# A change to a kernel

A Trainium2 kernel in raw Bass. Each change is traced through the code before it is run; then its result is given, and at the end why.

## The inputs

From the reference program:

~~~python
kernel_name = 'mk_hybrid_d1_jaxref_r8_01a65c'
~~~

The reference program's inputs, by name, type and shape:

~~~text
L0_attn_a_x: float32 [2, 2048, 128]
L0_attn_b_qkv_w: float32 [128, 384]
L0_attn_b_c1: float32 []
L0_attn_b_c2: float32 []
L0_attn_b_conv1_w: float32 [4, 1, 3]
L0_attn_b_gn_g: float32 [4]
L0_attn_b_gn_b: float32 [4]
L0_attn_b_conv2_w: float32 [1, 4, 3]
L0_attn_b_conv2_b: float32 [1]
L0_attn_b_ch_w1: float32 [128, 32]
L0_attn_b_ch_b1: float32 [32]
L0_attn_b_ch_w2: float32 [32, 128]
L0_attn_b_ch_b2: float32 [128]
L0_attn_b_proj_w: float32 [128, 128]
L0_attn_b_proj_b: float32 [128]
L0_ffn_wqkv: float32 [2, 128, 1536]
L0_ffn_q_scale: float32 [2, 64]
L0_ffn_k_scale: float32 [2, 64]
L0_ffn_wo: float32 [2, 512, 128]
L0_ffn_ln_g: float32 [2, 128]
L0_ffn_ln_b: float32 [2, 128]
L0_ffn_w1: float32 [2, 128, 682]
L0_ffn_b1: float32 [2, 682]
L0_ffn_w2: float32 [2, 341, 128]
L0_ffn_b2: float32 [2, 128]
~~~

## The kernel

This version passes the check below. Parts that the changes do not touch are left out, as marked.

~~~python
from collections import namedtuple
from contextlib import ExitStack
import numpy as np
import concourse.bass as bass
from concourse import mybir
F32 = mybir.dt.float32
BF16 = mybir.dt.bfloat16
F32R = mybir.dt.float32r
ALU = mybir.AluOpType
ACT = mybir.ActivationFunctionType
AX = mybir.AxisListType
NB, N, D = 2, 2048, 128
NT = N // 128
NH, DH, W = 8, 64, 64
HID = 341
CW = [114, 114, 113]
C0 = [0, 114, 228]
CH = 512
NCH = NB * N // CH
NTT = NB * NT
EPS = 1e-5
NEG = -1e30
# ... lines 23 to 29 stand in the diff
    def __init__(self, e):
        self.e = e
        self.stood = {}
    def wait_ge(self, sem, value):
        if value > 0 and self.stood.get(id(sem), 0) < value:
            self.stood[id(sem)] = value
            self.e.wait_ge(sem, value)
def build(nc, a, out):
    ctx = ExitStack()
    with ctx:
        def sb(name, shape, dt=F32):
            return ctx.enter_context(nc.sbuf_tensor(name, shape, dt))
        sem_names = (
            "ld_cst ld_x0 ld_x1 ld_x2 ld_x3 ld_mk ld_small ld_ffw ld_attw ld_w2 s_out "
            "end_pe end_act end_dve end_pool "
# ... lines 45 to 55 stand in the diff
        yT = sb("yT", [128, NB, N])
        HH = sb("HH", [128, NB, N], F32R)
        HL = sb("HL", [128, NB, N], F32R)
        wqh = sb("wqh", [128, 2, 3 * NH * DH], F32R)
        wql = sb("wql", [128, 2, 3 * NH * DH], F32R)
# ... lines 61 to 68 stand in the diff
        cw2 = sb("cw2", [32, D])
        cst = sb("cst", [128, 7, 128])
        cenr = sb("cenr", [128, 128], F32R)
        mk = sb("mk", [128, 2, 512], BF16)
        eye = sb("eye", [128, 512], BF16)
        idb = sb("idb", [128, 128], BF16)
        qks = sb("qks", [128, 2, 2, DH])
        b1c = sb("b1c", [114, 2, 6])
        b1r = sb("b1r", [114, 2, 6])
        vec = sb("vec", [128, 64])
        cstv = sb("cstv", [128, 8])
# ... lines 80 to 82 left out
        PS = ctx.enter_context(nc.psum_tensor("PS", [128, 8, 512], F32))
        counter = [0]
        def arena(scope, shape, dt=F32, parts=128):
            counter[0] += 1
            t = scope.enter_context(nc.sbuf_tensor(f"t{counter[0]}", [parts] + list(shape), dt))
            return t[tuple(slice(None) for _ in range(len(shape) + 1))]
        x_scope = ExitStack()
        with x_scope:
            x1 = x_scope.enter_context(nc.sbuf_tensor("x1", [128, NB, N], F32))
# ... lines 92 to 95 left out
            with ExitStack() as sc:
                BS = Names(ntok=arena(sc, [NT, 128]), nf=[arena(sc, [128]) for _ in range(3)],
                           nh=[arena(sc, [128], F32R) for _ in range(3)], nl=[arena(sc, [128], F32R) for _ in range(3)],
                           E=[arena(sc, [1024]) for _ in range(2)], Eh=[arena(sc, [N], F32R) for _ in range(3)],
                           El=[arena(sc, [N], F32R) for _ in range(3)], zz=arena(sc, [12]), stage=arena(sc, [1536]))
            with ExitStack() as sc:
                TT = NB * NT
                BW = Names(st=arena(sc, [5, NB * NT]), dd=[arena(sc, [4, 128]) for _ in range(3)],
                           d2=[arena(sc, [4, 128]) for _ in range(3)], dm=[arena(sc, [2, 128]) for _ in range(3)],
                           ysum=arena(sc, [NCH]), w=arena(sc, [16, NB * NT]),
                           h4=arena(sc, [4, NB * NT]), h5=arena(sc, [4, NB * NT]), h6=arena(sc, [4, NB * NT]),
                           h7=arena(sc, [4, NB * NT]), sm=arena(sc, [32]), wvT=arena(sc, [128]),
                           wpc=[arena(sc, [128]) for _ in range(2)], Mf=[arena(sc, [128]) for _ in range(2)],
                           Mh=[arena(sc, [128], F32R) for _ in range(2)], Ml=[arena(sc, [128], F32R) for _ in range(2)],
                           P=[arena(sc, [CH]) for _ in range(NCH)])
            with ExitStack() as sc:
                BO = Names(ob=[arena(sc, [4, 128]) for _ in range(8)])
            with ExitStack() as sc:
                BL = Names(sq=arena(sc, [NH * 2, DH]), qn=arena(sc, [NH * 2, DH]),
                           ta=[arena(sc, [NH * 2, DH]) for _ in range(2)], qh=arena(sc, [2 * NH * DH], BF16), ql=arena(sc, [2 * NH * DH], BF16),
                           tc=arena(sc, [NH * 2, DH]),
                           ss=arena(sc, [2, 32]), H=arena(sc, [2, 4, RQ * 128 + 64], BF16),
                           L=arena(sc, [2, 4, RQ * 128 + 64], BF16), mx=[arena(sc, [8], BF16) for _ in range(2)],
                           va=[arena(sc, [NH, DH + 1]) for _ in range(2)], vs=[arena(sc, [NH, DH + 1]) for _ in range(2)],
# ... lines 120 to 126 stand in the diff
            with ExitStack() as over:
                over.enter_context(nc.sbuf_tensor("under", [128, UNDER], F32))
                with ExitStack() as sc:
                    BR = Names(w1=arena(sc, [2, 2 * HID]), w1g=arena(sc, [2, 2 * HID]),
                               tb=[arena(sc, [4 * DH]) for _ in range(2)])
                with ExitStack() as sc:
                    BV = Names(wce=arena(sc, [258]), wceh=arena(sc, [258], F32R), wcel=arena(sc, [258], F32R))
                with ExitStack() as sc:
                    BF = Names(sq=arena(sc, [CH]), nf=arena(sc, [CH]),
                               gl=[arena(sc, [CH]) for _ in range(3)])
        def chunk(t, c):
            return t[:, c // 4, (c % 4) * CH:(c % 4 + 1) * CH]
# ... lines 139 to 165 left out
        def others_ended(e, stage):
            for s in (S.end_pe, S.end_act, S.end_dve, S.end_pool):
                e.wait_ge(s, stage)
        def halves(e, o, ah, al, bh, bl, more=False, stop=True):
            e.matmul(o, ah, bh, start=not more, stop=False, skip_group_check=True)
            e.matmul(o, ah, bl, start=False, stop=False, skip_group_check=True)
            return e.matmul(o, al, bh, start=False, stop=stop, skip_group_check=True)
        def load_sp(e):
# ... lines 174 to 176 left out
                e.e.dma_start(B0.xtok[:, 8 * i:8 * i + 8, :], xd[:, 8 * i:8 * i + 8, :]).then_inc(s, 16)
            e.e.dma_start(B0.mkf, a["c_mask"]).then_inc(S.ld_mk, 16)
            for i, n in enumerate(("L0_ffn_q_scale", "L0_ffn_k_scale")):
                e.e.dma_start(qks[:, :, i, :],
                              a[n].rearrange("(o l) d -> o l d", o=1).to_broadcast([128, 2, DH])).then_inc(S.ld_small, 16)
            for dst, src in small:
# ... lines 183 to 188 stand in the diff
                    e.wait_ge((S.ld_x0, S.ld_x1, S.ld_x2, S.ld_x3)[g // 2], 16)
                    e.wait_ge(S.in_x, g - 2 + 1)
                    for j in range(4):
                        mm = e.e.transpose(PS[:, g % 2, j * 128:(j + 1) * 128], B0.xtok[:, 4 * g + j, :], ident)
                    mm.then_inc(S.in_tr, 1)
            def norm(part):
# ... lines 195 to 219 left out
        def load_pool(e):
            plain_pool(e, x1, 0)
            for c in range(NCH):
                e.wait_ge(S.ln_hi, c + 1)
                e.e.tensor_tensor(chunk(HL, c), chunk(yT, c), chunk(HH, c).bitcast(F32), ALU.subtract).then_inc(S.ln_lo, 1)
# ... lines 225 to 262 left out
        def plain_act(e, src, k, part=range(0, NCH, 2)):
            for c in part:
                e.e.copy(chunk(HH, c), chunk(src, c)).then_inc(S.pl_hi, 1)
        def plain_dve(e, src, k, part):
            for c in part:
                e.e.tensor_copy(chunk(HH, c), chunk(src, c)).then_inc(S.pl_hi_dve, 1)
                e.wait_ge(S.pl_hi_dve, 4 * k + c // 2 + 1)
                e.e.tensor_tensor(chunk(HL, c), chunk(src, c), chunk(HH, c).bitcast(F32),
                                  ALU.subtract).then_inc(S.pl_lo_dve, 1)
        def plain_pool(e, src, k, part=range(0, NCH, 2)):
            for c in part:
# ... lines 274 to 276 left out
                e.e.tensor_tensor(chunk(HL, c), chunk(src, c), chunk(HH, c).bitcast(F32),
                                  ALU.subtract).then_inc(S.pl_lo_pool, 1)
        def layernorm_pe(e, k, B, ready, part=range(NCH + 2), banks=APART):
# ... lines 280 to 295 left out
        def layernorm_act(e, k, B, part=range(NCH + 2), banks=APART):
            for c in part:
                if c < NCH:
# ... lines 299 to 302 left out
                    e.e.activation(B.sq[c % 3], PS[:, banks.cen(c), :], ACT.Square).then_inc(S.ln_sq, 1)
                if 2 <= c < NCH + 2:
# ... lines 305 to 308 left out
                    e.e.activation(B.rs[(c - 2) % 3], PS[:, banks.var(c - 2), :], ACT.Ln, bias=eps_ap).then_inc(S.ln_ln, 1)
                    e.wait_ge(S.ln_ln, n + 1)
                    e.e.activation(B.rs[(c - 2) % 3], B.rs[(c - 2) % 3], ACT.Exp, scale=-0.5).then_inc(S.ln_rs, 1)
        def layernorm_dve(e, k, B, part=range(NCH), banks=APART, twice=False):
            for c in part:
                e.wait_ge(S.ln_rs, NCH * k + c + 1)
                e.e.tensor_tensor(chunk(yT, c), PS[:, banks.cen(c), :], B.rs[c % 3], ALU.mult).then_inc(S.ln_put, 1)
                if twice:
                    e.wait_ge(S.ln_put, NCH * k + c + 1)
                    e.e.tensor_copy(chunk(HH, c), chunk(yT, c)).then_inc(S.ln_hi, 1)
# ... lines 319 to 336 left out
        def normed_pool(e, k, twice):
            plain_pool(e, x1, k)
            for c in range(NCH):
                e.wait_ge(S.ln_hi, NCH * twice + c + 1)
                e.e.tensor_tensor(chunk(HL, c), chunk(yT, c), chunk(HH, c).bitcast(F32),
                                  ALU.subtract).then_inc(S.ln_lo, 1)
        def self_attention_sp(e, stage):
# ... lines 344 to 359 left out
                store_turn(NT * l + NT - 1)
            for l in range(2):
                e.wait_ge(S.w_lo, l)
                e.e.dma_start(BS.stage, a["L0_ffn_wqkv"][l]).then_inc(S.ld_attw, 16)
                e.e.dma_start(wo[:, l, :, :], a["L0_ffn_wo"][l].rearrange("(c p) d -> p c d", p=128)).then_inc(S.ld_attw, 16)
# ... lines 365 to 378 stand in the diff
                for g in range(4):
                    e.wait_ge(S.sa_out, 4 * b)
                    for j in range(4):
                        t = 4 * g + j
                        mm = e.e.transpose(PS[:, 4 + g, j * 128:(j + 1) * 128], yT[:, b, t * 128:(t + 1) * 128], ident)
                    mm.then_inc(S.sa_tr, 1)
            for b in range(NB):
                for m in range(NT + 2):
                    if m == 1:
                        rows(b)
                    for h in range(2):
                        if m < NT:
# ... lines 391 to 393 left out
                            for j in range(2):
                                ms = slice(m * 128, (m + 1) * 128)
                                ns = slice((2 * h + j) * 512, (2 * h + j + 1) * 512)
                                mm = halves(e.e, PS[:, 2 * h + j, :], HH[:, b, ms], HL[:, b, ms], HH[:, b, ns], HL[:, b, ns])
                            mm.then_inc(S.sa_sc, 1)
                        if m >= 2:
# ... lines 400 to 405 left out
                            for j in (2 * h, 2 * h + 1):
# ... lines 407 to 410 left out
                                mm = e.e.matmul(o, BS.nl[k], BS.Eh[k][:, js], start=False, stop=(q == NT - 1))
                            if h == 1:
                                mm.then_inc(S.sa_pv, 1)
            pe_end(e)
        def self_attention_act(e, stage):
            others_ended(e, stage)
            for t in range(NTT):
                m = t % NT
                for h in range(2):
# ... lines 420 to 423 left out
                    e.e.activation(BS.E[h], PS[:, 2 * h:2 * h + 2, :].rearrange("p a b -> p (a b)"), ACT.Exp,
                                   bias=cstv[:, 1:2],
                                   accum_out=BS.zz[:, 2 * (m % 3) + h:2 * (m % 3) + h + 1]).then_inc(S.sa_ex, 1)
                    e.wait_ge(S.sa_ex, i + 1)
                    e.wait_ge(S.sa_pv, t - 3 + 1)
                    e.e.copy(BS.Eh[m % 3][:, h * 1024:(h + 1) * 1024], BS.E[h]).then_inc(S.sa_hi, 1)
                if t == NT + 8:
                    e.wait_ge(S.sa_out, 4)
                    plain_act(e, x1, 1, (0, 2))
                if t in (4, 12):
# ... lines 434 to 444 stand in the diff
            for b in range(NB):
                for g in range(4):
                    e.wait_ge(S.sa_tr, 4 * b + g + 1)
                    e.e.tensor_copy(BS.ntok[:, 4 * g:4 * g + 4, :].rearrange("p a b -> p (a b)"),
                                    PS[:, 4 + g, :]).then_inc(S.sa_tok, 1)
                for m in range(NT):
# ... lines 451 to 453 left out
                    for h in range(2):
                        hs = slice(h * 1024, (h + 1) * 1024)
                        e.wait_ge(S.sa_hi, 2 * t + h + 1)
                        e.wait_ge(S.sa_pv, t - 3 + 1)
                        e.e.tensor_tensor(BS.El[q][:, hs], BS.E[h], BS.Eh[q][:, hs].bitcast(F32),
                                          ALU.subtract).then_inc(S.sa_lo, 1)
                    zz = BS.zz
# ... lines 461 to 467 left out
                    e.e.tensor_scalar(BS.nf[q], BS.ntok[:, m, :], zz[:, 9 + q:10 + q], None, ALU.mult).then_inc(S.sa_z, 1)
                    e.wait_ge(S.sa_z, 4 * t + 3)
                    e.wait_ge(S.sa_pv, t - 3 + 1)
                    e.e.tensor_copy(BS.nh[q], BS.nf[q]).then_inc(S.sa_z, 1)
                    e.wait_ge(S.sa_z, 4 * t + 4)
                    e.e.tensor_tensor(BS.nl[q], BS.nf[q], BS.nh[q].bitcast(F32), ALU.subtract).then_inc(S.sa_n, 1)
# ... lines 474 to 478 left out
        def self_attention_pool(e, stage):
            others_ended(e, stage)
# ... lines 481 to 488 left out
            for l in range(2):
                e.wait_ge(S.w_hi, l + 1)
                e.e.tensor_tensor(wql[:, l, :], BS.stage, wqh[:, l, :].bitcast(F32), ALU.subtract).then_inc(S.w_lo, 1)
            e.wait_ge(S.ld_small, 16 * (len(small) + 2))
            e.wait_ge(S.ld_ffw, 16 * 2)
            for l in range(2):
# ... lines 495 to 505 stand in the diff
            return i // NTT, i % NTT // NT, i % NT
        NP = NC + 1
        def cols(p):
            return slice(0, CH) if p < NC - 1 else slice((p - NC + 1) * CH // 2, (p - NC + 2) * CH // 2)
        def wide(p):
            return slice(0, CH) if p < NC - 1 else slice(0, CH // 2)
# ... lines 512 to 530 stand in the diff
        def layer_of(p):
            return min(p // NCH, 1)
        def fed_shifts(u, p):
            return 16 * ((2 * NP + 4) * u + 2 * (p + 1) + min(p, NC - 1) // 4 + 1)
        STEPS = TS + 4
        def evicted(u, C, i):
            return (3 * NC - 4) * u + 3 * C + i + 1
# ... lines 538 to 541 left out
        def layers_sp(e, stage, u, k):
            others_ended(e, stage)
            hi = lambda i: TS * u + i
            def shifted(ys, C, sem):
                b, n0 = C % NCH // 4, C % 4 * CH
                e.e.dma_start(ys[0:64, :], yT[0:64, b, n0:n0 + CH]).then_inc(sem, 16)
                if n0:
                    e.e.dma_start(ys[64:128, :], yT[64:128, b, n0 - 1:n0 + CH - 1]).then_inc(sem, 16)
                else:
                    e.e.dma_start(ys[64:128, 0:1], cstv[64:128, 2:3]).then_inc(sem, 16)
                    e.e.dma_start(ys[64:128, 1:CH], yT[64:128, b, 0:CH - 1]).then_inc(sem, 16)
            def shift_for_attention(C):
                e.wait_ge(S.sl_lo, NC * u + C)
                if C >= NCH:
                    e.wait_ge(S.ff_out, NP * u + C - NCH + 1)
# ... lines 557 to 559 left out
            def shift_half(p):
                h = p - NC + 1
                n0 = 3 * CH + h * CH // 2
                e.wait_ge(S.sl_lo, NC * u + NC)
                e.wait_ge(S.la_out, hi(TS - 4 + 2 * h + 1) + 1)
                e.e.dma_start(BL.ysl[0:64, cols(p)], yT[0:64, 1, n0:n0 + CH // 2]).then_inc(S.ys_f, 16)
                e.e.dma_start(BL.ysl[64:128, cols(p)], yT[64:128, 1, n0 - 1:n0 + CH // 2 - 1]).then_inc(S.ys_f, 16)
            def shift_for_feed_forward(C):
                e.wait_ge(S.ff_nf, NP * u + C)
# ... lines 569 to 627 left out
        def layers_pe(e, stage, u, k):
# ... lines 629 to 634 left out
            def first_weights():
                e.wait_ge(S.ln_put, NCH * k + NCH)
                e.wait_ge(S.w_g, 2)
                e.wait_ge(S.ld_small, 16 * (len(small) + 2))
                for l in range(2):
                    for x in range(2):
                        e.e.matmul(PS[:, 4 + 2 * l + x, 0:HID], cen, BR.w1g[:, l, HID * x:HID * x + HID], start=True,
                                   stop=True).then_inc(S.w_c, 1)
                for l in range(2):
                    for i in range(6):
                        s0, wd = HID * (i // 3) + C0[i % 3], CW[i % 3]
                        mm = e.e.matmul(PS[0:wd, 3, 6 * l + i:6 * l + i + 1], BR.w1[:, l, s0:s0 + wd],
                                        vec[:, 2 + l:3 + l], start=True, stop=True)
                mm.then_inc(S.w_bm, 1)
            def project(i):
# ... lines 650 to 652 left out
                e.wait_ge(S.sl_lo, NC * u + i // 4 + 1)
                e.wait_ge(S.la_qn, hi(i))
                for x in range(2):
                    xs = slice(x * 512, (x + 1) * 512)
                    mm = halves(e.e, PS[:, x, :], h, hl, wqh[:, l, xs], wql[:, l, xs])
                mm.then_inc(S.la_pj, 1)
            def values(i):
# ... lines 660 to 664 left out
                e.wait_ge(S.w_1l, 4)
                halves(e.e, PS[:, 4, :], h, hl, wqh[:, l, 1024:1536], wql[:, l, 1024:1536]).then_inc(S.la_v, 1)
            def maxima(i):
# ... lines 668 to 671 left out
                e.wait_ge(S.w_bb, 1)
# ... lines 673 to 676 left out
                for c in range(4):
                    for w in range(2):
                        for s in range(2):
                            mm = e.e.matmul(PS[rows[w], 2 + s, 128 * c:128 * c + 128],
# ... lines 681 to 683 left out
                mm.then_inc(S.la_mx, 1)
# ... lines 685 to 705 left out
            def take_off_maxima(i):
                e.wait_ge(S.la_mr, hi(i) + 1)
                for s in range(2):
                    for c in range(4):
                        mm = e.e.matmul(PS[:, 4 + s, 128 * c:128 * c + 128],
                                        BL.mx[i % 2][:, 4 * s + c:4 * s + c + 1].to_broadcast([128, 128]), idb[:, :],
                                        start=False, stop=True, skip_group_check=True)
                mm.then_inc(S.la_s, 1)
            def gather(i):
# ... lines 715 to 721 left out
                for h in range(NH):
                    for w in range(2):
                        V = (BL.vs if w == 0 else BL.va)[i % 2]
                        qs = slice(128 * (h // 2) + 64 * w, 128 * (h // 2) + 64 * w + 64)
                        mm = e.e.matmul(PS[rows[w], 6 + h // 4, 65 * (h % 4):65 * (h % 4) + 65], BL.PT[i % 2][:, h % 2, qs],
                                        V[:, h, :], start=True, stop=True, skip_group_check=True)
                mm.then_inc(S.la_d, 1)
            def turn_result(i):
                e.wait_ge(S.la_ot, hi(i) + 1)
                o = BL.o.rearrange("p b h d -> p (b h d)")
                for j in range(4):
                    mm = e.e.transpose(PS[:, 7, j * 128:(j + 1) * 128], o[:, j * 128:(j + 1) * 128], ident)
                mm.then_inc(S.la_ox, 1)
            def project_out(i):
# ... lines 736 to 739 left out
                if chunk_at(i + 4, 9) is not None:
                    e.wait_ge(S.ff_sq, NP * u + chunk_at(i + 4, 9) + 1)
                for j in range(4):
                    mm = e.e.matmul(PS[:, 5, 0:128], wo[:, l, j, :], BL.ot[:, j, :], start=(j == 0), stop=(j == 3))
                mm.then_inc(S.la_po, 1)
            def fed_banks_free(s):
                if chunk_at(s, 11) is not None:
                    e.wait_ge(S.ff_ev, evicted(u, chunk_at(s, 11), 1))
                if chunk_at(s, 12) is not None:
                    e.wait_ge(S.ff_ev, evicted(u, chunk_at(s, 12), 2))
                if chunk_at(s, 16) is not None:
                    e.wait_ge(S.ff_out, NP * u + chunk_at(s, 16) + 1)
                if chunk_at(s, 13) is not None:
                    e.wait_ge(S.ff_hf, 3 * (NP * u + chunk_at(s, 13)) + 2)
                if chunk_at(s, 14) is not None:
                    e.wait_ge(S.ff_hf, 3 * (NP * u + chunk_at(s, 14)) + 3)
                if chunk_at(s, 10) is not None:
                    e.wait_ge(S.ff_nf, NP * u + chunk_at(s, 10) + 1)
            def first(C, i, x, bank, sem):
                l, c1 = layer_of(C), HID * x + C0[i]
                e.wait_ge(S.nh_lo, NP * u + C + 1)
                e.wait_ge(S.w_1h, 4)
                e.wait_ge(S.w_1l, 4)
                cs = slice(c1, c1 + CW[i])
                halves(e.e, PS[0:CW[i], bank, wide(C)], w1h[:, l, cs], w1l[:, l, cs], fed(HH, C), fed(HL, C)).then_inc(sem, 1)
            def centred(C, bank):
                e.wait_ge(S.sf_lo, NP * u + C + 1)
                e.wait_ge(S.la_e, hi(min(4 * C + 6, TS - 1)) + 1)
                e.wait_ge(S.la_out, hi(min(4 * C + 5, TS - 1)) if bank == 5 else 0)
                e.e.matmul(PS[:, bank, wide(C)], cenr[:, :], fed(HH, C), start=True, stop=False)
                e.e.matmul(PS[:, bank, wide(C)], cenr[:, :], fed(HL, C), start=False, stop=True).then_inc(S.ff_cen, 1)
            def variance(C, bank):
                e.wait_ge(S.ff_sq, NP * u + C + 1)
# ... lines 773 to 784 stand in the diff
                    e.wait_ge(S.la_ot, hi(min(s - 4, TS - 1)) + 1)
                if chunk_at(s, 11) is not None:
                    first(chunk_at(s, 11), 0, 1, 6, S.ff_g)
                if chunk_at(s, 12) is not None:
                    first(chunk_at(s, 12), 2, 1, 6, S.ff_g)
                if chunk_at(s, 13) is not None:
                    first(chunk_at(s, 13), 0, 0, 6, S.ff_l)
                if chunk_at(s, 10) is not None:
                    variance(chunk_at(s, 10), 6)
            def feed_bank_7(s):
                if chunk_at(s, 9) is not None:
                    centred(chunk_at(s, 9), 5)
                if s == STEPS - 1:
                    centred(NC - 1, 4)
                if s >= 4:
                    e.wait_ge(S.la_oe, hi(min(s - 4, TS - 1)) + 1)
                if chunk_at(s, 11) is not None:
                    first(chunk_at(s, 11), 1, 1, 7, S.ff_g)
                if chunk_at(s, 16) is not None:
# ... lines 804 to 808 left out
            def result(g, bank, tiles=range(4)):
                for j in tiles:
                    mm = e.e.transpose(PS[:, bank, j * 128:(j + 1) * 128], chunk(x1, g)[:, j * 128:(j + 1) * 128], ident)
                mm.then_inc(S.ou_tr, 1)
# ... lines 813 to 846 left out
            A, B, Z0, Z1 = NC - 3, NC - 2, NC - 1, NC
# ... lines 848 to 850 left out
            e.wait_ge(S.ff_ev, evicted(u, B, 1))
# ... lines 852 to 863 left out
            e.wait_ge(S.ff_out, NP * u + A + 1)
# ... lines 865 to 867 left out
            e.wait_ge(S.ff_nf, NP * u + Z0 + 1)
            first(Z0, 0, 1, 1, S.ff_g)
            e.wait_ge(S.ff_ge, 3 * (NP * u + B) + 3)
            first(Z0, 1, 1, 6, S.ff_g)
            e.wait_ge(S.ff_hf, 3 * (NP * u + B) + 1)
            first(Z0, 2, 1, 3, S.ff_g)
            e.wait_ge(S.ff_hf, 3 * (NP * u + B) + 2)
            first(Z0, 0, 0, 2, S.ff_l)
            e.wait_ge(S.ff_hf, 3 * (NP * u + B) + 3)
            first(Z0, 1, 0, 0, S.ff_l)
            first(Z0, 2, 0, 5, S.ff_l)
            for i, bank in enumerate((1, 6, 3)):
                e.wait_ge(S.ff_ge, 3 * (NP * u + Z0) + i + 1)
                first(Z1, i, 1, bank, S.ff_g)
            for i, bank in enumerate((2, 0, 5)):
                e.wait_ge(S.ff_hf, 3 * (NP * u + Z0) + i + 1)
                first(Z1, i, 0, bank, S.ff_l)
            if u == 1:
                e.wait_ge(S.ou_cp, 3)
            second(B, 4)
# ... lines 888 to 893 stand in the diff
            e.wait_ge(S.ff_ge, 3 * (NP * u + Z1) + 2)
            second(Z1, 6)
            if u == 0:
                pe_end(e)
            else:
                e.wait_ge(S.ff_out, NP * u + Z0 + 1)
                result(7, 3, range(2))
                e.wait_ge(S.ff_out, NP * u + Z1 + 1)
                result(7, 0, range(2, 4))
        def layers_act(e, stage, u, k):
            others_ended(e, stage)
# ... lines 905 to 907 left out
            def first_weights():
                for l in range(2):
                    for x in range(2):
                        e.wait_ge(S.w_c, 2 * l + x + 1)
                        e.e.copy(w1h[:, l, HID * x:HID * x + HID], PS[:, 4 + 2 * l + x, 0:HID]).then_inc(S.w_1h, 1)
# ... lines 913 to 922 left out
            def high(i):
# ... lines 924 to 926 left out
                e.e.copy(BL.qh, BL.ta[i % 2].rearrange("p a b -> p (a b)")).then_inc(S.la_hi, 1)
            def high_there(i):
                e.wait_ge(S.la_mr, hi(i))
                e.wait_ge(S.la_hi, hi(i) + 1)
                e.wait_ge(S.w_bb, 1)
                e.e.copy(PS[:, 2:4, :].rearrange("p a b -> p (a b)"), BL.qh).then_inc(S.la_hp, 1)
            def copy_values(i):
# ... lines 934 to 938 left out
                e.e.copy(BL.va[i % 2][:, :, 0:DH], PS[:, 4, :].rearrange("p (h d) -> p h d", d=DH)).then_inc(S.la_va, 1)
# ... lines 940 to 944 left out
            def copy_result(i):
                e.wait_ge(S.la_ox, hi(i) + 1)
                e.wait_ge(S.la_po, hi(i))
                e.e.copy(BL.ot.rearrange("p c q -> p (c q)"), PS[:, 7, :]).then_inc(S.la_oe, 1)
            def high_for_attention(C):
# ... lines 950 to 953 left out
                e.e.copy(attended(HH, C), BL.ysl).then_inc(S.sl_hi, 1)
            def high_for_feed_forward(C):
# ... lines 956 to 959 left out
                elif C >= 2:
                    e.wait_ge(S.ff_l, 3 * (G - 2) + 3)
                e.e.copy(fed(HH, C), shifted_in(C)).then_inc(S.sf_hi, 1)
            def square(C, bank):
                G = NP * u + C
                e.wait_ge(S.ff_cen, G + 1)
                e.wait_ge(S.ff_var, G)
                e.e.activation(BF.sq[:, cols(C)], PS[:, bank, wide(C)], ACT.Square).then_inc(S.ff_sq, 1)
            def deviation(C, bank):
                G = NP * u + C
                e.wait_ge(S.ff_var, G + 1)
                e.wait_ge(S.ff_nf, G)
                e.e.activation(PS[:, bank, wide(C)], PS[:, bank, wide(C)], ACT.Ln, bias=eps_ap).then_inc(S.ff_ln, 1)
                e.wait_ge(S.ff_ln, G + 1)
                e.e.activation(PS[:, bank, wide(C)], PS[:, bank, wide(C)], ACT.Exp, scale=-0.5).then_inc(S.ff_rs, 1)
            def high_normed(C):
                G = NP * u + C
                e.wait_ge(S.ff_nf, G + 1)
                e.e.copy(fed(HH, C), BF.nf).then_inc(S.nh_hi, 1)
            def gate(C, i, bank):
                n = 3 * (NP * u + C) + i
                wd, l = CW[i], C // NCH
                e.wait_ge(S.ff_g, n + 1)
                e.wait_ge(S.ff_hf, n - 3 + 1)
                e.wait_ge(S.w_bb, 1)
                e.e.activation(BF.gl[i][0:wd, :], PS[0:wd, bank, :], ACT.Identity,
                               bias=b1r[0:wd, l, 3 + i:4 + i]).then_inc(S.ff_ev, 1)
            def gelus(C, some):
                for i in some:
                    e.wait_ge(S.ff_ev, evicted(u, C, i))
                    e.e.activation(BF.gl[i][0:CW[i], :], BF.gl[i][0:CW[i], :], ACT.Gelu).then_inc(S.ff_ge, 1)
            def gelu_there(C, i, bank):
                n = 3 * (NP * u + C) + i
                e.wait_ge(S.ff_g, n + 1)
                e.wait_ge(S.ff_hf, 3 * (NP * u + min(C, NC - 1) - 1) + i + 1)
                e.e.activation(BF.gl[i][0:CW[i], cols(C)], PS[0:CW[i], bank, wide(C)], ACT.Gelu,
                               bias=b1r[0:CW[i], layer_of(C), 3 + i:4 + i]).then_inc(S.ff_ge, 1)
            def result(g, bank, n=4):
# ... lines 998 to 1008 stand in the diff
            norm(range(5, 7))
            for s in range(STEPS):
                on = lambda lag: 0 <= s - lag < TS
                after_gelus = chunk_at(s, 13) is not None
                if chunk_at(s, 11) is not None:
# ... lines 1014 to 1024 left out
                if s == STEPS - 1:
                    if u == 1:
                        result(2, 0)
                    square(NC - 1, 4)
# ... lines 1029 to 1034 left out
                if chunk_at(s, 9) is not None:
                    square(chunk_at(s, 9), 5)
                if chunk_at(s, 10) is not None:
                    deviation(chunk_at(s, 10), 6)
                if chunk_at(s, 8) is not None:
# ... lines 1040 to 1042 left out
                if chunk_at(s, 11) is not None:
                    gate(chunk_at(s, 11), 0, 6)
                    gate(chunk_at(s, 11), 1, 7)
                if chunk_at(s, 12) is not None:
                    gelus(chunk_at(s, 12), range(3))
                    e.e.preload_act_table_set("natural_log_exp_and_others")
                if on(0):
                    rnorms(s)
                if s == 0:
# ... lines 1052 to 1062 stand in the diff
                    high_for_feed_forward(NC - 1)
                    if u == 1:
                        result(0, 2)
            B, Z0, Z1 = NC - 2, NC - 1, NC
            deviation(Z0, 1)
            gelus(B, range(2))
            high_for_feed_forward(Z1)
# ... lines 1070 to 1088 stand in the diff
            else:
                result(5, 1)
                result(6, 4)
                result(7, 3, 2)
        def layers_dve(e, stage, u, k):
            others_ended(e, stage)
# ... lines 1095 to 1097 left out
            def first_weights():
                for l in range(2):
                    for x in range(2):
                        e.wait_ge(S.w_1h, 2 * l + x + 1)
                        xs = slice(HID * x, HID * x + HID)
                        e.e.tensor_tensor(w1l[:, l, xs], PS[:, 4 + 2 * l + x, 0:HID], w1h[:, l, xs].bitcast(F32),
                                          ALU.subtract).then_inc(S.w_1l, 1)
                e.wait_ge(S.w_bm, 1)
                for l in range(2):
                    for i in range(6):
                        wd, at = CW[i % 3], 6 * l + i
                        o = e.e.tensor_tensor(b1r[0:wd, l, i:i + 1], PS[0:wd, 3, at:at + 1], b1c[0:wd, l, i:i + 1], ALU.add)
                o.then_inc(S.w_bb, 1)
# ... lines 1111 to 1154 left out
            def add_out(i):
                _, b, t = tile(i)
# ... lines 1157 to 1159 left out
            def scaled(C, bank):
                G = NP * u + C
                e.wait_ge(S.ff_rs, G + 1)
                e.wait_ge(S.nh_lo, NP * u + min(C, NC - 1))
                e.e.tensor_tensor(BF.nf[:, cols(C)], PS[:, bank, wide(C)], shifted_in(C), ALU.mult).then_inc(S.ff_nf, 1)
            def gated(C, i, bank):
                n = 3 * (NP * u + C) + i
# ... lines 1167 to 1174 stand in the diff
                                         BF.gl[i][0:wd, cols(C)], ALU.add, ALU.mult).then_inc(S.ff_hf, 1)
            def add_second(C, bank):
                l, c = layer_of(C), min(C, NC - 1)
                dst = chunk(x1 if l else yT, c % NCH)[:, cols(C)]
                e.wait_ge(S.ff_m2, NP * u + C + 1)
                if l:
                    e.wait_ge(S.res, NCH * u + c - NCH + 1)
                e.e.scalar_tensor_tensor(dst, PS[:, bank, wide(C)], vec[:, 4 + l:5 + l], dst, ALU.add, ALU.add).then_inc(S.ff_out, 1)
# ... lines 1183 to 1197 left out
            for s in range(STEPS):
# ... lines 1199 to 1208 left out
                if chunk_at(s, 13) is not None:
# ... lines 1210 to 1214 left out
                if chunk_at(s, 10) is not None:
                    scaled(chunk_at(s, 10), 6)
                if chunk_at(s, 13) is not None:
                    gated(chunk_at(s, 13), 1, 7)
                if chunk_at(s, 14) is not None:
                    gated(chunk_at(s, 14), 2, 7)
                if chunk_at(s, 16) is not None:
                    add_second(chunk_at(s, 16), 7)
                if on(4):
                    add_out(s - 4)
                if u == 0 and s == 1:
                    first_weights()
                if on(2):
                    reduce_maxima(s - 2)
# ... lines 1229 to 1239 stand in the diff
                e.wait_ge(S.nh_hi, NP * u + p + 1)
                e.e.tensor_tensor(fed(HL, p), BF.nf[:, cols(p)], fed(HH, p).bitcast(F32), ALU.subtract).then_inc(S.nh_lo, 1)
            A, B, Z0, Z1 = NC - 3, NC - 2, NC - 1, NC
            scaled(Z0, 1)
            split_normed(Z0)
            add_second(A, 7)
            e.wait_ge(S.sf_hi, NP * u + Z1 + 1)
            e.e.tensor_tensor(fed(HL, Z1), shifted_in(Z1), fed(HH, Z1).bitcast(F32), ALU.subtract).then_inc(S.sf_lo, 1)
            gated(B, 0, 3)
            gated(B, 1, 2)
            gated(B, 2, 0)
            if u == 1:
                result(4, 4)
            scaled(Z1, 7)
            split_normed(Z1)
            for i, bank in enumerate((2, 0, 5)):
# ... lines 1256 to 1266 stand in the diff
                dve_end(e)
            else:
                result(7, 0, 2)
        def layers_pool(e, stage, u, k):
            others_ended(e, stage)
# ... lines 1272 to 1287 left out
            def low_for_attention(C):
                e.wait_ge(S.sl_hi, NC * u + C + 1)
                e.e.tensor_tensor(attended(HL, C), BL.ysl, attended(HH, C).bitcast(F32), ALU.subtract).then_inc(S.sl_lo, 1)
            def low_for_feed_forward(C):
                e.wait_ge(S.sf_hi, NP * u + C + 1)
                e.e.tensor_tensor(fed(HL, C), shifted_in(C), fed(HH, C).bitcast(F32), ALU.subtract).then_inc(S.sf_lo, 1)
# ... lines 1294 to 1303 stand in the diff
                e.e.tensor_tensor(chunk(x1, c), chunk(x1, c), chunk(yT, c), ALU.add).then_inc(S.res, 1)
            low_for_attention(0)
            for s in range(STEPS):
                if chunk_at(s, 11) is not None:
                    low_normed(chunk_at(s, 11))
                if 0 <= s - 1 < TS:
                    rope(s - 1)
                if chunk_at(s, 8) is not None:
# ... lines 1312 to 1330 stand in the diff
            wb2 = wb[:, 0:256].rearrange("p (a b) -> p a b", b=128)
            e.wait_ge(S.ld_small, 16 * (len(small) + 2))
            wm = BV.wce[:, 256:258]
            e.e.tensor_reduce(wm, wb2, AX.X, ALU.add).then_inc(S.wv_w, 1)
            e.wait_ge(S.wv_w, 1)
            e.e.tensor_scalar(wm, wm, 1.0 / 128, None, ALU.mult).then_inc(S.wv_w, 1)
            e.wait_ge(S.wv_w, 2)
            e.e.tensor_tensor(BV.wce[:, 0:256].rearrange("p (a b) -> p a b", b=128), wb2,
                              wm.rearrange("p (a o) -> p a o", o=1).to_broadcast([128, 2, 128]),
                              ALU.subtract).then_inc(S.wv_w, 1)
# ... lines 1341 to 1343 left out
            e.e.tensor_tensor(BV.wcel, BV.wce, BV.wceh.bitcast(F32), ALU.subtract).then_inc(S.wv_w, 1)
# ... lines 1345 to 1355 left out
        def weighted_values_pe(e, stage):
# ... lines 1357 to 1360 left out
            def statistics(j):
# ... lines 1362 to 1368 left out
                for s in range(2):
                    h, hl = tokens(HH, 2 * j + s), tokens(HL, 2 * j + s)
                    mm = halves(e.e, PS[:, 2 * (j % 3) + s, 0:258], h, hl, BV.wceh, BV.wcel)
                mm.then_inc(S.wv_p, 1)
            def neighbours(src, nch):
                view = lambda ap: ap.rearrange("p (c b t) -> p c b t", b=NB, t=NT)
                s = view(src)
                for d, (m, ed) in enumerate(((sdn, edn), (sup, eup))):
# ... lines 1377 to 1381 left out
                    mm = e.e.matmul(do, ed, di, start=False, stop=True, skip_group_check=True)
                mm.then_inc(S.wv_nb, 1)
# ... lines 1384 to 1407 left out
            for c in range(NCH):
# ... lines 1409 to 1412 left out
                halves(e.e, PS[:, c % 3, :], BW.Mh[c // 4], BW.Ml[c // 4], chunk(HH, c), chunk(HL, c)).then_inc(S.wv_x, 1)
            e.wait_ge(S.wv_ex, 1)
            e.wait_ge(S.wv_z, NCH)
            for c in range(NCH):
# ... lines 1417 to 1421 left out
                for j in range(4):
                    t = 4 * c + j
                    mm = e.e.matmul(PS[:, c, 128 * j:128 * j + 128], BW.w[:, 5, t:t + 1].to_broadcast([128, 128]), ident,
                                    start=True, stop=True, skip_group_check=True)
                mm.then_inc(S.wv_bs, 1)
            pe_end(e)
        def weighted_values_act(e, stage):
# ... lines 1429 to 1445 left out
            e.e.copy(BW.wvT, PS[:, 0, 0:128]).then_inc(S.wv_c, 1)
# ... lines 1447 to 1459 left out
            for b in range(NB):
                e.wait_ge(S.wv_v, 2 + b)
                e.e.copy(BW.Mf[b], PS[:, 1 + b, 0:128]).then_inc(S.wv_c, 1)
                e.wait_ge(S.wv_c, 2 + b)
                e.e.copy(BW.Mh[b], BW.Mf[b]).then_inc(S.wv_bc, 1)
# ... lines 1465 to 1476 left out
        def weighted_values_pool(e, stage):
# ... lines 1478 to 1484 left out
            for c in range(NCH):
                e.e.tensor_tensor(chunk(x1, c), chunk(x1, c), vec[:, 6:7].to_broadcast([128, CH]), ALU.add).then_inc(S.wv_nx, 1)
                if c == 1:
                    for b in range(NB):
                        e.wait_ge(S.wv_bc, b + 1)
                        e.e.tensor_tensor(BW.Ml[b], BW.Mf[b], BW.Mh[b].bitcast(F32), ALU.subtract).then_inc(S.wv_bm, 1)
# ... lines 1491 to 1648 left out
    sc = base[None, :] ** ((t.astype(np.float64) - N // 2) / (W // 2))[:, None]
# ... lines 1650 to 1652 left out
    C = np.stack([dup(8 * c * sc), dup(c / sc)], 1)
    S = np.stack([sgn(8 * s * sc), sgn(s / sc)], 1)
# ... lines 1655 to 1658 left out
    I = np.eye(128, dtype=f)
# ... lines 1660 to 1692 left out
~~~

## The check

Each version is built for the chip and then run in the instruction-level simulator with its race detector on. The run must end, and the outputs must be finite and agree with the reference within bounds. A version can fail by a data race, a semaphore race, a deadlock, NaN or inf, wrong values, a read of memory that it has not written, or a refusal by the build. The simulator fills memory that was never written with NaN and refuses most reads of bytes that still belong to an earlier tile. The race detector takes semaphore waits and drains, with what follows from them, as order. Queue order serves between TensorE's matmuls and transposes, except in the row-tile case below; on another engine it does not order a compute instruction's write after an earlier compute instruction's read, whatever the distance. It also counts as data races, when nothing orders them, two engines on one PSUM bank and 32-partition quadrant, reads included; two matmuls from different row tiles of one tiling mode into one bank and quadrant; and two Pool instructions in which different Q7 cores both read or both write the same 16 partitions, the cores being counted from each operand's start partition. A wait on an engine's compute instruction covers its earlier compute instructions. Most reads of SBUF or PSUM bytes last written under another tensor's name are refused, padding included.

## Change 1, to the kernel above

~~~diff
--- before.py
+++ after.py
@@ -23,7 +23,7 @@
 RQ = 4
 TS = 2 * NTT
 NC = 2 * NCH
-UNDER = 19104
+UNDER = 19616
 def Names(**kw):
     return namedtuple("Names", list(kw))(**kw)
 class Waiter:
@@ -45,11 +45,11 @@
             "in_tr in_x c_dve "
             "pl_hi pl_hi_dve pl_lo_dve pl_lo_pool ln_cen ln_sq ln_var ln_ln ln_rs ln_put ln_hi ln_lo "
             "sa_tr sa_tok sa_sc sa_ex sa_hi sa_lo sa_z sa_n sa_pv sa_out "
-            "w_hi w_lo w_g w_2h w_2l w_c w_1h w_1l w_bm w_bb "
+            "w_hi w_lo w_g w_c w_1h w_1l w_bm w_bb "
             "tb_ld tr_ld tr_sc tr_st ys_l sl_hi sl_lo ys_f sf_hi sf_lo "
             "la_pj la_sq la_ss la_rn la_qn la_ta la_tc la_rp la_hi la_hp la_lo la_ht la_lt la_mx la_mr "
             "la_v la_va la_own la_past la_s la_e la_d la_rc la_ot la_ox la_oe la_po la_out la_k0 "
-            "ff_cen ff_sq ff_var ff_ln ff_rs ff_nf nh_hi nh_lo ff_g ff_ev ff_ge ff_l ff_hf ff_hi ff_lo ff_m2 ff_out "
+            "ff_cen ff_sq ff_var ff_ln ff_rs ff_nf nh_hi nh_lo ff_g ff_ev ff_ge ff_l ff_hf ff_m2 ff_out "
             "res wv_w wv_p wv_c wv_sq wv_dd wv_mn wv_dm wv_rd wv_sum wv_ch wv_nb wv_gm wv_ga wv_cw wv_sg wv_ex wv_v wv_bc wv_bm "
             "wv_bs wv_z wv_o wv_x wv_nx wv_pw ou_tr ou_ca ou_cp").split()
         S = Names(**{n: ctx.enter_context(nc.semaphore(n)) for n in sem_names})
@@ -61,8 +61,7 @@
         wo = sb("wo", [128, 2, 4, D])
         w1h = sb("w1h", [128, 2, 2 * HID], F32R)
         w1l = sb("w1l", [128, 2, 2 * HID], F32R)
-        w2h = sb("w2h", [114, 2, 3, D], F32R)
-        w2l = sb("w2l", [114, 2, 3, D], F32R)
+        w2 = sb("w2", [114, 2, 3, D])
         wb = sb("wb", [128, 3 * D])
         wp = sb("wp", [128, D])
         cw1 = sb("cw1", [128, 32])
@@ -120,7 +119,7 @@
                            PT=[arena(sc, [2, 512]) for _ in range(2)], rc=[arena(sc, [2, 4, 1]) for _ in range(2)],
                            o=arena(sc, [2, 4, DH]), ot=arena(sc, [4, 128]),
                            tb=[arena(sc, [4 * DH]) for _ in range(4)], ysl=arena(sc, [CH]), ysf=arena(sc, [CH]),
-                           hf=[arena(sc, [CH]) for _ in range(2)])
+                           hf=[arena(sc, [CH]) for _ in range(3)])
                 rows4 = lambda ap: ap.rearrange("p a b c -> p (a b c)")
                 BM = Names(sq=[BL.PT[0][:, 0, :], BL.PT[0][:, 1, :], BL.PT[1][:, 0, :]],
                            rs=[BL.PT[1][:, 1, :], rows4(BL.o), BL.ot.rearrange("p a b -> p (a b)")])
@@ -183,6 +182,9 @@
                 e.e.dma_start(dst, src).then_inc(S.ld_small, 16)
             for l in range(2):
                 e.e.dma_start(BR.w1[:, l, :], a["L0_ffn_w1"][l]).then_inc(S.ld_ffw, 16)
+            for l in range(2):
+                for i in range(3):
+                    e.e.dma_start(w2[0:CW[i], l, i, :], a["L0_ffn_w2"][l, C0[i]:C0[i] + CW[i], :]).then_inc(S.ld_w2, 16)
         def load_pe(e):
             def turn(part):
                 for g in part:
@@ -365,14 +367,8 @@
                 if l == 0:
                     layer_turns(0)
                 e.wait_ge(S.ld_attw, 32 * (l + 1))
-            e.wait_ge(S.w_lo, 2)
-            for l in range(2):
-                for i in range(3):
-                    e.e.dma_start(raw_w2(l)[0:CW[i], i, :], a["L0_ffn_w2"][l, C0[i]:C0[i] + CW[i], :]).then_inc(S.ld_w2, 16)
             layer_turns(1)
             e.wait_ge(S.tr_st, 16 * 2 * NT)
-        def raw_w2(l):
-            return BS.stage[:, 384 * l:384 * l + 384].rearrange("p (i d) -> p i d", d=D)
         def self_attention_pe(e, stage):
             others_ended(e, stage)
             def rows(b):
@@ -434,11 +430,6 @@
                     l = t // 8
                     e.wait_ge(S.ld_attw, 32 * (l + 1))
                     e.e.copy(wqh[:, l, :], BS.stage).then_inc(S.w_hi, 1)
-                if t in (18, 22):
-                    l = (t - 16) // 4
-                    e.wait_ge(S.ld_w2, 16 * 6)
-                    e.e.copy(w2h[:, l, 0:2, :], raw_w2(l)[0:114, 0:2, :])
-                    e.e.copy(w2h[0:CW[2], l, 2, :], raw_w2(l)[0:CW[2], 2, :]).then_inc(S.w_2h, 1)
             act_end(e)
         def self_attention_dve(e, stage):
             others_ended(e, stage)
@@ -495,11 +486,6 @@
                 e.e.tensor_tensor(BR.w1g[:, l, :], BR.w1[:, l, :], vec[:, l:l + 1].to_broadcast([128, 2 * HID]),
                                   ALU.mult).then_inc(S.w_g, 1)
             scale_turns(1)
-            for l in range(2):
-                e.wait_ge(S.w_2h, l + 1)
-                e.e.tensor_tensor(w2l[:, l, 0:2, :], raw_w2(l)[0:114, 0:2, :], w2h[:, l, 0:2, :].bitcast(F32), ALU.subtract)
-                e.e.tensor_tensor(w2l[0:CW[2], l, 2, :], raw_w2(l)[0:CW[2], 2, :], w2h[0:CW[2], l, 2, :].bitcast(F32),
-                                  ALU.subtract).then_inc(S.w_2l, 1)
             plain_pool(e, x1, 1, (0, 2))
             pool_end(e)
         def tile(i):
@@ -512,19 +498,13 @@
         def shifted_in(p):
             return BL.ysf if p < NC - 1 else BL.ysl[:, cols(p)]
         def product(p, i):
-            if p == NC - 2 and i == 2:
-                return BL.o.rearrange("p b h d -> p (b h d)")[0:CW[i], :]
             if p < NC - 1:
-                return BL.hf[(p + i) % 2][0:CW[i], :]
+                return BL.hf[i][0:CW[i], :]
             return BL.PT[p - NC + 1][0:CW[i], i // 2, i % 2 * CH // 2:(i % 2 + 1) * CH // 2]
         def attended(t, C):
             return t[:, 0, (C % 2) * CH:(C % 2 + 1) * CH]
         def fed(t, p):
             return t[:, 0, (2 + p % 2) * CH:(3 + p % 2) * CH] if p < NC - 1 else t[:, 0, cols(p)]
-        def hidden(t, p, i):
-            if p < NC - 1:
-                return t[0:CW[i], 1, i * CH:(i + 1) * CH]
-            return t[0:CW[i], i // 2, (1, 3, 3)[i] * CH:((1, 3, 3)[i] + 1) * CH][:, cols(p)]
         def chunk_at(s, r):
             C, rest = divmod(s - r, 4)
             return C if rest == 0 and 0 <= C < NC else None
@@ -773,12 +753,10 @@
                 e.e.matmul(PS[:, bank, wide(C)], avg, BF.sq[:, cols(C)], start=True, stop=True).then_inc(S.ff_var, 1)
             def second(C, bank):
                 l = layer_of(C)
-                e.wait_ge(S.w_2l, 2)
+                e.wait_ge(S.ld_w2, 16 * 6)
                 for i in range(3):
-                    e.wait_ge(S.ff_lo, 3 * (NP * u + C) + i + 1)
-                    wd = slice(0, CW[i])
-                    mm = halves(e.e, PS[:, bank, wide(C)], w2h[wd, l, i, :], w2l[wd, l, i, :], hidden(HH, C, i), hidden(HL, C, i),
-                                more=i > 0, stop=i == 2)
+                    e.wait_ge(S.ff_hf, 3 * (NP * u + C) + i + 1)
+                    mm = e.e.matmul(PS[:, bank, wide(C)], w2[0:CW[i], l, i, :], product(C, i), start=i == 0, stop=i == 2)
                 mm.then_inc(S.ff_m2, 1)
             def feed_bank_6(s):
                 if s >= 4:
@@ -888,6 +866,7 @@
             e.wait_ge(S.ff_nf, NP * u + Z1 + 1)
             second(Z0, 7)
             if u == 1:
+                e.wait_ge(S.ff_ge, 3 * (NP * u + Z1) + 1)
                 result(5, 1)
                 e.wait_ge(S.ff_out, NP * u + B + 1)
                 result(6, 4)
@@ -998,11 +977,6 @@
                 e.wait_ge(S.ou_tr, g + 1)
                 e.wait_ge(S.la_lo, hi(TS - 1) + 1)
                 e.e.copy(BO.ob[g][:, 0:n, :].rearrange("p a b -> p (a b)"), PS[:, bank, 0:128 * n]).then_inc(S.ou_ca, 1)
-            def high_hidden(C, i):
-                n = 3 * (NP * u + C) + i
-                e.wait_ge(S.ff_hf, n + 1)
-                e.wait_ge(S.ff_m2, NP * u + min(C, NC - 2))
-                e.e.copy(hidden(HH, C, i), product(C, i)).then_inc(S.ff_hi, 1)
             plain_act(e, x1, k, (4, 6) if u == 0 else (0, 2, 4, 6))
             norm(range(5))
             high_for_attention(0)
@@ -1052,11 +1026,6 @@
                     norm(range(8, NCH + 2))
                 if u == 0 and s == 1:
                     first_weights()
-                if chunk_at(s, 13) is not None:
-                    high_hidden(chunk_at(s, 13), 0)
-                    high_hidden(chunk_at(s, 13), 1)
-                if chunk_at(s, 14) is not None:
-                    high_hidden(chunk_at(s, 14), 2)
                 if chunk_at(s, -2):
                     high_for_attention(chunk_at(s, -2))
                 if s == STEPS - 2:
@@ -1070,19 +1039,12 @@
             gelu_there(B, 2, 6)
             square(Z1, 5)
             e.e.preload_act_table_set("natural_log_exp_and_others")
-            high_hidden(B, 0)
-            high_hidden(B, 1)
             deviation(Z1, 7)
             e.e.preload_act_table_set("gelu_and_others")
             for i, bank in enumerate((1, 6, 3)):
                 gelu_there(Z0, i, bank)
-            high_hidden(B, 2)
             for i, bank in enumerate((1, 6, 3)):
                 gelu_there(Z1, i, bank)
-            for i in range(3):
-                high_hidden(Z0, i)
-            for i in range(3):
-                high_hidden(Z1, i)
             if u == 0:
                 e.e.preload_act_table_set("natural_log_exp_and_others")
                 act_end(e)
@@ -1167,8 +1129,8 @@
                 wd, l = CW[i], layer_of(C)
                 e.wait_ge(S.ff_l, n + 1)
                 e.wait_ge(S.ff_ge, n + 1)
-                if C < NC - 2 or C == NC - 2 and i < 2:
-                    e.wait_ge(S.ff_lo, n - 2 + 1)
+                if C < NC - 1:
+                    e.wait_ge(S.ff_m2, NP * u + C)
                 else:
                     e.wait_ge(S.la_ox, hi(TS - 1) + 1)
                 e.e.scalar_tensor_tensor(product(C, i), PS[0:wd, bank, wide(C)], b1r[0:wd, l, i:i + 1],
@@ -1229,11 +1191,6 @@
                 if u == 1 and s == STEPS - 2:
                     result(1, 3)
                     result(3, 1)
-            def low_hidden(p, i):
-                e.wait_ge(S.ff_lo, 3 * (NP * u + NC - 1))
-                e.wait_ge(S.ff_hi, 3 * (NP * u + p) + i + 1)
-                e.e.tensor_tensor(hidden(HL, p, i), product(p, i), hidden(HH, p, i).bitcast(F32),
-                                  ALU.subtract).then_inc(S.ff_lo, 1)
             def split_normed(p):
                 e.wait_ge(S.ff_nf, NP * u + p + 1)
                 e.e.tensor_copy(fed(HH, p), BF.nf[:, cols(p)]).then_inc(S.nh_hi, 1)
@@ -1256,11 +1213,7 @@
                 gated(Z0, i, bank)
             for i, bank in enumerate((2, 0, 5)):
                 gated(Z1, i, bank)
-            for i in range(3):
-                low_hidden(Z0, i)
             add_second(B, 4)
-            for i in range(3):
-                low_hidden(Z1, i)
             add_second(Z0, 7)
             add_second(Z1, 6)
             if u == 0:
@@ -1294,10 +1247,6 @@
             def low_normed(C):
                 e.wait_ge(S.nh_hi, NP * u + C + 1)
                 e.e.tensor_tensor(fed(HL, C), BF.nf, fed(HH, C).bitcast(F32), ALU.subtract).then_inc(S.nh_lo, 1)
-            def low_hidden(C, i):
-                e.wait_ge(S.ff_hi, 3 * (NP * u + C) + i + 1)
-                e.e.tensor_tensor(hidden(HL, C, i), product(C, i), hidden(HH, C, i).bitcast(F32),
-                                  ALU.subtract).then_inc(S.ff_lo, 1)
             def add_residual(C):
                 c = C - NCH
                 e.wait_ge(S.la_out, hi(4 * C + 3) + 1)
@@ -1312,19 +1261,12 @@
                     low_for_feed_forward(chunk_at(s, 8))
                 if chunk_at(s, -1):
                     low_for_attention(chunk_at(s, -1))
-                if chunk_at(s, 13) is not None:
-                    low_hidden(chunk_at(s, 13), 0)
-                    low_hidden(chunk_at(s, 13), 1)
-                if chunk_at(s, 14) is not None:
-                    low_hidden(chunk_at(s, 14), 2)
                 if chunk_at(s, 12) is not None and chunk_at(s, 12) >= NCH:
                     add_residual(chunk_at(s, 12))
                 if s == STEPS - 2:
                     low_for_feed_forward(NC - 1)
             add_residual(NC - 2)
             add_residual(NC - 1)
-            for i in range(3):
-                low_hidden(NC - 2, i)
             if u == 0:
                 pool_end(e)
         def value_weights_dve(e):
~~~

### Trace

1. Diff in order.
- UNDER goes 19104 → 19616 fp32.
- Semaphores `w_2h w_2l ff_hi ff_lo` go.
- `w2h`, `w2l` (F32R) become one fp32 `w2` [114,2,3,128].
- `BL.hf` gets a third buffer.
- Six w2 DMAs move into `load_sp`, on `ld_w2`; the `raw_w2` loads, ACT copies and Pool subtractions go, with their waits.
- `product` for chunks below NC-1 becomes `hf[i]`; `hidden` goes.
- `second` becomes three fp32 matmuls waiting on `ff_hf`.
- PE gains a `ff_ge` wait before `result(5,1)`.
- `high_hidden` and all `low_hidden` go.
- `gated` waits on `ff_m2` in place of `ff_lo`.

2. Space. Persistent tensors: minus 2·3072 plus 3072 bytes = -3072. The arena under `BR/BV/BF` grows by 512·4 = 2048. The sum falls by 1024 bytes.
Does BL fit below UNDER? In fp32 words: sq, qn 2048; ta 2048; qh, ql 1024; tc 1024; ss 64; H, L 4608; mx about 8 to 16; va, vs 2080; PT 2048; rc 16; o, ot 1024; tb 1024; ysl, ysf 1024; hf 1536. Total 19576 to 19584, under 19616. BS is 2048+1152+2048+12288+12+1536 = 19084, also below. `BF` and `BR` stay clear of `hf[2]`.

3. w2 load. Writes are `w2[0:CW[i], l, i, :]` from `C0[i]`, 114, 114 and 113 rows; the read is `w2[0:CW[i], l, i, :]`, the same rows and name. Six DMAs add 96, and `second` waits `16 * 6`, the full total, so mixed partial increments cannot satisfy it early. Nothing else writes w2, so an early load has no reader to overtake.

4. Operands of `second`. The stationary operand is w2 [K=CW, 128] fp32, the moving one product [K, 512 or 256] fp32, both from partition 0. Output is 512 fp32, one bank. `variance` uses the same fp32 form with `avg` and `BF.sq`. Flags `start=i == 0`, `stop=i == 2` make one group that clears its bank once. The result is at least as exact as the split form.

5. Self-attention removals. SP loses `w_lo` ≥ 2 before `raw_w2`; that guarded only the reuse of `BS.stage`. The l=1 load still waits `w_lo` ≥ 1. Pool loses `w_2h` waits before `plain_pool(x1, 1, (0, 2))`. The ACT copies for it run at t = 24 after `sa_out` ≥ 4, later than the removed t = 18 and 22 work, so the lost waits gave less order than that. The Pool-side wait on `pl_hi` is in a left-out line the change does not touch.

6. `hf[i]` reuse. DVE `gated(C, i)` writes `hf[i]`; the last reader is `second(C-1)`. It now waits `ff_m2` ≥ NP·u + C. For u=0, C=0 the value is 0 and there is no reader. C=1 waits 1, the count after `second(0)`. C=14 waits 15−1 = 14, after `second(13)`. u=1, C=0 waits 17, after all of u=0. In each case the increment rides the last matmul of `second`, and matmuls complete in order.

7. Does that wait deadlock? `second(C-1)` is issued at PE step 4(C-1)+16 = 4C+12; `gated(C,0)` is at DVE step 4C+13. For C=1: PE step 16, DVE step 17. `second(0)` needs `ff_hf` 3, from `gated(0,2)` at DVE step 14. PE `fed_banks_free(17)` waits `ff_hf` 3+2, after `second(0)` on PE. Last: A=13 would be step 68 = STEPS, so it falls in the tail; DVE does `add_second(A, 7)` before `gated(B, 0, 3)`, and PE waits `ff_out` A+1, so its `second(A)` comes before. No cycle.

8. Z0 and Z1 products sit in `PT[0]`, `PT[1]` and wait `la_ox` = hi(TS-1)+1. That transpose follows every gather reading PT through `la_ot`. Z0 and Z1 use different buffers. B with i=2 formerly used `BL.o`; it now uses `hf[2]`, covered by step 6.

9. RAW on product: `second(C)` waits `ff_hf` 3(NP·u+C)+i+1, incremented by the DVE write itself. Each matmul has its own count.

10. What did `ff_lo` give PE in the tail? It implied ACT had reached `high_hidden`, past the Z1 gelus.
- `result(5,1)` overwrites bank 1, read by `gelu_there(Z1,0,1)`; the new `ff_ge` 3(NP·u+Z1)+1 closes it.
- `second(Z0,7)`: bank 7 was read by `scaled(Z1, 7)`; `ff_nf` Z1+1 covers it.
- `second(Z1,6)`: `gelu_there(Z1,1,6)` is covered by the `ff_ge` +2 line.
- `second(B,4)`: `square(NC-1,4)` lies behind `ff_nf` Z0+1 through sq, var, rs. For u=1, `ou_cp` 3 covers DVE `result(4,4)` after results 1 and 3.
- `result(6,4)`: `ff_out` B+1 covers the DVE read of bank 4.
- `result(7,3)`: bank 3 was read by `gelu_there(Z1,2,3)`. `second(Z1)` waits for `gated(Z1,2)`, which waits `ff_ge` for it; so closed.
- `result(7,0)`: `gated(Z1,1,0)` is covered by the same `ff_hf`.

11. Main loop banks. `fed_banks_free` has its own counts: `evicted`, `ff_out`, `ff_hf` +2 and +3, `ff_nf`. `second(C, 7)` follows `la_oe`, the ACT read of bank 7, and `gated(C,2,7)` by `ff_hf` 3C+3. None of these used `ff_lo`.

12. ACT loses `ff_hf` and `ff_m2` waits. Does `gate` overwrite `gl[i]` too soon? It keeps `ff_hf` n-3+1, the previous reader. `gelu_there` keeps its wait on B's product; Z0 and Z1 write separate `cols`. `high_normed` waits `ff_nf`, which lies behind `centred`; reuse two chunks later has `ff_l` 3(G-2)+3. ACT's `result` copies keep `ou_tr`. `result(0,2)` and `result(2,0)` follow the removed `high_hidden(A,2)` in ACT order, so the old `ff_lo` never covered their bank reads.

13. Pool loses `ff_hi` waits. `low_normed` keeps `nh_hi`, `low_for_feed_forward` keeps `sf_hi`, and `add_residual` keeps `la_out`. DVE's x1 addition keeps `res`. Could Pool now run ahead onto x1 readers? The plain copies of x1 precede attention projections, behind `la_out`.

14. DVE tail: `gated(Z1)`, `add_second(B)`, `add_second(Z0)`, `add_second(Z1)`. PE issues `second(B)` after `first(Z1, ...)`, which needs only Z0's `ff_hf`. PE's new wait needs ACT's first Z1 gelu, which needs `ff_g` already issued and `ff_hf` of B. It is satisfiable.

15. Stage ends still go through `others_ended`, so the overlays of BL by later arenas, `hf[2]` included, follow the last `second`. In u=1 `BO.ob` covers words 0 to 4095, clear of hf and PT.

16. No fault was found. The riskiest new access is the `hf[i]` overwrite, closed by `e.wait_ge(S.ff_m2, NP * u + C)`, followed by the bank 1 transpose, closed by the new `ff_ge` wait. The remaining risk is an order in left-out PE tail lines that leaned on `ff_lo`. A pass is expected.

Verdict before the run: it passes the check (chance of passing: 87 in 100).

### Result

The version passed the check. It also gave the right result on a Trainium2 chip.

## Why change 1 passed

A near version failed with a data race:

~~~text
PsumBankConflict: PSUM bank conflict (core 0): PE WRITE(PS) and the earlier Activation READ(PS) both use PSUM bank 1, partitions 0-31, and nothing orders them: the earlier instruction is Activation instruction #1719 and engine PE is only synchronized with Activation instructions through #1718.
Prior Instruction I-30094 : ACT Activation wait:S[ff_g]>=100 out=[dt.float32@t111_set+256:[[512, 114], [1, 256]]] in=[dt.float32@PS_set+512:[[4096, 114], [1, 256]], dt.float32@b1r_set+9:[[12, 114], [1, 1]], 1, 0] func=ActivationFunctionType.Gelu  update:S[ff_ge]++1
[cut]
~~~

From that version to this one:

~~~diff
--- before.py
+++ after.py
@@ -867,4 +867,5 @@
             second(Z0, 7)
             if u == 1:
+                e.wait_ge(S.ff_ge, 3 * (NP * u + Z1) + 1)
                 result(5, 1)
                 e.wait_ge(S.ff_out, NP * u + B + 1)
~~~

The change could most easily break at PE's bank 1 near the end of `u == 1`. `gelu_there(Z1, 0, 1)` on ACT reads bank 1, and PE then overwrites it with `result(5, 1)`.

The kernel before the change ordered this without naming it. `second(Z0, 7)` waited for `ff_lo`, which DVE's `low_hidden(Z0, i)` raised after `ff_hi`. ACT raised that in `high_hidden(Z0, i)`, queued behind all three Z1 gelus.

The new `second(Z0, 7)` waits only for `ff_hf` 3·32+3 = 99. `gated(Z0, 2, 5)` raises that after `ff_ge` 99, the last Z0 gelu. The Z1 gelu that reads bank 1 is `ff_ge` 100, one later. The added `e.wait_ge(S.ff_ge, 3 * (NP * u + Z1) + 1)` is 3·33+1 = 100 and names exactly that read.

The near version lacks only this line. Its message shows the ACT Gelu waiting `S[ff_g]>=100` and reading PS+512 (bank 1), with PE synchronized through #1718 against reader #1719. The PE writer is not named; it is likely the first transpose of `result(5, 1)`.

The deciding rule is in the message and the PSUM page: two engines on one bank and 32-partition quadrant need an order, reads included. The later rewrites of banks 6 and 3 stand behind the `ff_ge` +2 wait and behind `second(Z1, 6)`, which needs `gated(Z1, 2, 5)`.

The trace in hindsight. The forecast was right. Step 10 decided it: it asked what `ff_lo` had implied for PE and closed bank 1 with the new `ff_ge` line. The near version's message confirms that pair.

Step 14 is false where it says `first(Z1, ...)` "needs only Z0's `ff_hf`": the first three calls wait for Z0's `ff_ge`, 3·(NP·u+15)+i+1. Its conclusion of no cycle stands.

Step 12 is false in "the old `ff_lo` never covered their bank reads": the old `second(B, 4)` waited for B's `ff_lo`, behind `high_hidden(B, 0)`, which follows both copies on ACT. That came after PE's `first(Z0, ...)` writes to banks 2 and 0, so it protected neither.

Steps 5, 8 and 13 lean partly on left-out lines; the pass settles their order doubts for the checker.

To carry over. When a removed stage on one engine also carried waits, find which earlier reads on that engine's queue its semaphore implied were finished, and compare the last count that the replacement wait implies with the count of each PSUM read whose bank is overwritten next.
